# A change to a kernel

A Trainium2 kernel in raw Bass. Each change is traced through the code before it is run; then its result is given, and at the end why.

## The inputs

From the reference program:

~~~python
kernel_name = 'mk_gnn_resnorm_d1_gnn_r8_3df9fb'
_drawn_inputs = setup_inputs
def setup_inputs(seed: int=0):
    np.random.seed(seed)
    _w = jnp.asarray
    def _rec_inputs():
        import jax
        import jax.numpy as jnp
        _gk = jax.random.key(seed)
        x = -0.0006008 + 1.001 * jax.random.normal(jax.random.fold_in(_gk, 1), (6250, 128), jnp.float32)
        src = jax.random.randint(jax.random.fold_in(_gk, 2), (100000,), 0, 6250, jnp.int32)
        dst = jax.random.randint(jax.random.fold_in(_gk, 3), (100000,), 0, 6250, jnp.int32)
        _o = jnp.argsort(dst, stable=True)
        src = src[_o]
        dst = dst[_o]
        edge_attr_128 = 0.000167468 + 1.0002 * jax.random.normal(jax.random.fold_in(_gk, 11), (100000, 128), jnp.float32)
        return (x, src, dst, edge_attr_128)
    x, src, dst, edge_attr_128 = _rec_inputs()
    def _L0_gnn_setup():
        import jax, jax.numpy as jnp
        import numpy as np
        N_NODES = 2500
        N_EDGES = 40000
        D = 128
        LN_EPS = 1e-05
        key = jax.random.key(seed)
        k1, k2, k3, k4 = jax.random.split(key, 4)
        x = jax.random.normal(k1, (N_NODES, D), dtype=jnp.float32)
        edge_index = jax.random.randint(k2, (2, N_EDGES), 0, N_NODES, dtype=jnp.int64)
        edge_attr = jax.random.normal(k3, (N_EDGES, D), dtype=jnp.float32)
        W = jax.random.normal(k4, (3 * D, D), dtype=jnp.float32) / np.sqrt(3 * D)
        b = jnp.zeros((D,), dtype=jnp.float32)
        gamma = jnp.ones((D,), dtype=jnp.float32)
        beta = jnp.zeros((D,), dtype=jnp.float32)
        return {'x': x, 'edge_index': edge_index, 'edge_attr': edge_attr, 'W': W, 'b': b, 'gamma': gamma, 'beta': beta}
    _L0_gnn_all = _L0_gnn_setup()
    _L0_gnn_in = {k: v for k, v in _L0_gnn_all.items() if k in ('W', 'b', 'gamma', 'beta')}
    del _L0_gnn_all
    return {'x': x, 'src': src, 'dst': dst, 'edge_attr_128': edge_attr_128, 'L0_gnn_W': _L0_gnn_in['W'], 'L0_gnn_b': _L0_gnn_in['b'], 'L0_gnn_gamma': _L0_gnn_in['gamma'], 'L0_gnn_beta': _L0_gnn_in['beta']}
def setup_inputs(seed=0):
    import zlib
    import numpy as np
    out = dict(_drawn_inputs(seed))
    spreads = {'L0_gnn_b': (0.0, 0.1), 'L0_gnn_gamma': (1.0, 0.2), 'L0_gnn_beta': (0.0, 0.1)}
    factors = {}
    for name, (base, spread) in spreads.items():
        noise = np.random.default_rng([zlib.crc32(name.encode()), seed]).standard_normal(out[name].shape)
        drawn = base * np.exp(spread * noise) if base else spread * noise
        out[name] = jnp.asarray(drawn.astype(out[name].dtype))
    for name, factor in factors.items():
        out[name] = (out[name] * factor).astype(out[name].dtype)
    return out
~~~

## The kernel

This version passes the check below. Parts that the changes do not touch are left out, as marked.

~~~python
import concourse.bass as bass
from concourse import mybir
from contextlib import ExitStack
F32 = mybir.dt.float32
BF16 = mybir.dt.bfloat16
I32 = mybir.dt.int32
ALU = mybir.AluOpType
ACT = mybir.ActivationFunctionType
AX = mybir.AxisListType
P = 128
D = 128
LN_EPS = 1e-5
COLS = 8
GE = P * COLS
HALF = GE // 2
# ... lines 16 to 18 left out
UJ = UNIT // P
# ... lines 20 to 27 left out
WR = 3 * WN
DU = 7
DV = 8
DC = 16
def bass_gnn_resnorm(nc, x, src, dst, edge, W, b, gamma, beta, out):
# ... lines 33 to 36 left out
    NG = -(-E // GE)
    OVER = NG * GE - E
    C = NG * COLS
# ... lines 40 to 73 left out
    with ctx:
        def sb(name, shape, dt=F32):
            return ctx.enter_context(nc.sbuf_tensor(name, shape, dt))
        def sem(name):
            return ctx.enter_context(nc.semaphore(name))
        def sems(name, n):
            return [sem(f"{name}{i}") for i in range(n)]
        bank = [ctx.enter_context(nc.psum_tensor(f"bank{i}", [P, 512], F32)) for i in range(8)]
# ... lines 82 to 88 left out
        before = sb("before", [P, P], BF16)
# ... lines 90 to 96 left out
        more = sb("more", [P, NB])
        w_mean = sb("w_mean", [P, 3])
        wc = sb("wc", [P, 3, D])
# ... lines 100 to 143 left out
        sums = room[:, 0:SUMS].rearrange("p (t c) -> p t c", t=NB)
# ... lines 145 to 171 left out
        only = small[:, at2:at2 + 4 * NB].rearrange("p (c b) -> p c b", c=4)
# ... lines 173 to 189 left out
        DM = DU * DC
# ... lines 191 to 203 left out
        eT = [turn[:, h * HALF:(h + 1) * HALF] for h in range(2)]
# ... lines 205 to 212 left out
        same = prod[:].rearrange("p j b -> p (j b)").bitcast(BF16)
# ... lines 214 to 237 left out
        CH = 7
# ... lines 239 to 248 left out
        yshift = y_small[:, NB * 10:NB * 11]
        B_BANK = (6, 7, 0, 1)
        E_BANK, H_BANK, T_BANK, A_BANK, O_BANK = 1, 2, 4, 5, 7
        ranks_early = bank[0][:, 0:BK]
        ranks_ps = bank[T_BANK][:, 384:384 + BK]
        turned = bank[T_BANK][:].bitcast(BF16)[:, 0:SJ * P]
        iota_ps = bank[T_BANK][:, 256:256 + P]
        o_ps = [bank[k][:, 0:2 * ROW].rearrange("p (v c) -> p v c", v=2) for k in (O_BANK, 0)]
        s_iota = sem("iotas_made")
        s_zero = sem("pool_constants_made")
        s_const = sem("dve_constants_made")
        s_idx_in = sem("src_loaded")
        s_dst_in = sem("dst_loaded")
        s_w = sem("weights_loaded")
        s_v = sem("gamma_loaded")
        s_vb = sem("other_vectors_loaded")
        s_x = sems("x_part_loaded", 6)
        s_xl = sem("x_last_loaded")
        s_dve = sem("dve_chain")
        s_wc = sem("weights_centred")
        s_bias = sem("bias_centred")
        s_idx_f = sem("indices_as_float")
        s_idx_t = sem("indices_turned")
        s_col = sem("index_columns_read")
        s_digit = sem("block_digits_made")
        s_dcnt = sem("digits_counted")
        s_spread = sem("digit_counts_spread")
        s_tot = sem("blocks_totalled")
        s_fold = sem("fold_tables_made")
        s_cc = sem("columns_counted")
        s_ccr = sem("column_counts_copied")
        s_pc = sem("columns_of_a_group_added")
        s_pt = sem("group_counts_spread")
        s_cnt = sem("edges_counted")
        s_dup = sem("repeats_counted")
        s_cnt_r = sem("counts_read")
        s_cum = sem("counts_summed")
        s_base = sem("starts_made")
        s_win = sem("windows_found")
        s_wbc = sem("windows_turned")
        s_wi = sem("windows_known")
        s_near = sem("window_offsets_made")
        s_near_st = sem("window_offsets_stored")
        s_xt = sem("x_turned")
        s_xc = sem("xT_copied")
        s_bm = sem("b_multiplied")
        s_bhi = sem("b_high_made")
        s_br = sem("b_high_taken_off")
        s_bmid = sem("b_mid_made")
        s_brr = sem("b_mid_taken_off")
        s_blo = sem("b_low_made")
        s_tab = sems("b_stored", 4)
        s_pads = sem("pads_known")
        s_fill = sem("odd_pads_filled")
        s_l0 = sem("units_by_group_known")
        s_lt = sem("units_by_group_turned")
        s_lr = sem("unit_of_each_place_known")
        s_lb = sem("unit_of_each_place_spread")
        s_fill0 = sem("even_pads_filled")
        s_l1 = sem("list_rows_made")
        s_l2 = sem("list_rows_picked")
        s_l3 = sem("list_entries_made")
        s_l4 = sem("list_entries_turned")
        s_list = sem("list_made")
        s_am = sem("a_multiplied")
        s_ahi = sem("a_high_made")
        s_ar = sem("a_high_taken_off")
        s_amid = sem("a_mid_made")
        s_arr = sem("a_mid_taken_off")
        s_alo = sem("a_low_made")
        s_ready = sem("summing_rooms_cleared")
        s_iota_ps = sem("iota_in_psum")
        s_rbase = sem("rank_bases_made")
        s_turn = sem("pool_turns")
        e_ready = sems("e_loaded", RING)
        e_turned = sem("e_turned")
        eT_ready = sem("eT_copied")
        w_ready = sems("window_loaded", RING)
        n_ready = sems("window_offsets_loaded", RING)
        b_sum = sem("b_parts_added")
        hdt_made = sem("dst_selectors_made")
        hot_made = sem("block_onehot_made")
        h_done = sem("edges_multiplied")
        rank_mm = sem("ranks_summed")
        rank_read = sem("ranks_read")
        rank_sum = sem("ranks_reduced")
        pos_ready = sem("positions_made")
        lo_ready = sem("node_numbers_staged")
        st_ready = sem("rows_staged")
        st_free = sems("rows_scattered", RING)
        dst_t = sem("dst_turned")
        dsti_ready = sem("dst_indices_made")
        b_ready = sems("b_rows_gathered", RING)
        hs_ready = sems("hs_loaded", HS_RING)
        n_sel = sem("selectors_made")
        n_selT = sem("selectors_turned")
        n_selTc = sem("selT_copied")
        n_a = sem("a_rows_selected")
        n_pre = sem("pre_made")
        n_ssq = sem("squares_summed")
        n_std = sem("std_made")
        n_rs = sem("rstd_made")
        n_msg = sem("messages_made")
        n_o = sem("messages_summed")
        n_run = sem("runs_made")
        f_gain = sem("sums_times_gain")
        f_px = sem("x_and_lift_added")
        f_eb = sem("edges_times_lift")
        f_add = sem("terms_added")
        f_st = sem("final_stats")
        f_mv = sem("final_mean_and_variance")
        f_sd = sem("final_std")
        f_sc = sem("final_scales")
        f_ya = sem("act_final_rows")
        f_yd = sem("dve_final_rows")
        f_out = sem("output_stored")
        FIRST_REPEATS = 14
        COUNT_BANK = (7, 4)
        NCC = -(-(C // DC) // 4)
        FOLD_AT, A_AT, LIST_AT = (NCC + 1) // 2, 7, 8
        RANKS_AT = LIST_AT // 2 + 6
        assert 2 * RANKS_AT <= LEAD and A_AT + NQ <= LEAD - 2 and LIST_AT + 10 <= LEAD - FETCH and FOLD_AT < LIST_AT
        U0 = 5
        U1 = (NG - 1) // RING - 1
        def below(n, d, lim):
            return isinstance(n, int) and n + d < lim
        def group_trips(eng, step):
            for g in range(RING * U0):
                step(g, g % RING, g // RING)
            with eng.Fori(U0, U1) as u:
                for k in range(RING):
                    step(u * RING + k, k, u)
            for g in range(RING * U1, NG):
                step(g, g % RING, g // RING)
        def every_group(step):
            for g in range(NG):
                step(g, g % RING, g // RING)
        def pair_of(g, h):
            s = 2 * g + h - LEAD
            return s, s % HS_RING, s // HS_RING * 2, s // HS_RING
        def pair_trips(eng, step):
            whole = FUSED // HS_RING
            for s in range(-4, HS_RING):
                step(s, s % HS_RING, s // HS_RING * 2, s // HS_RING, lambda lag, s=s: s + lag >= 0)
            with eng.Fori(1, whole) as i:
                for c in range(HS_RING):
                    step(i * HS_RING + c, c, i * 2, i, lambda lag: True)
            for s in range(whole * HS_RING, FUSED):
                step(s, s % HS_RING, s // HS_RING * 2, s // HS_RING, lambda lag: True)
        def drain_trips(eng, n_trips, step):
            first = LOOPED // PAIRS
            for s in range(FUSED, LOOPED):
                step(s, s % HS_RING, s // HS_RING * 2, None, lambda lag: True)
            with eng.Fori(first, n_trips + (first - 1)) as i:
                for c in range(PAIRS):
                    step(i * PAIRS + c, c, i, None, lambda lag: True)
            for t in range(-PAIRS, 3):
                step((n_trips + first) * PAIRS + t, t % PAIRS, n_trips + first + t // PAIRS, None, lambda lag, t=t: t + lag < 0)
        HS_TURN = FUSED + FETCH
        hs_first = [next(m for m in range(HS_TURN, HS_TURN + PAIRS) if m % PAIRS == k) for k in range(PAIRS)]
        hs_base = [len(range(k, HS_TURN, HS_RING)) - hs_first[k] // PAIRS for k in range(PAIRS)]
        def hs_at(s, c, q, r, lag):
            if isinstance(s, int):
                m = s + lag
                if m < HS_TURN:
                    return m % HS_RING, m // HS_RING + 1
# ... lines 415 to 446 left out
        def _(sp):
# ... lines 448 to 560 left out
            for c in range(NCH):
                lo, hi = c * CH, (c + 1) * CH
# ... lines 563 to 567 left out
                if c < NCH - 1:
                    sp.dma_start(out_v[:, lo:hi, :], y2[:, lo:hi, :]).then_inc(f_out, 16)
                else:
                    sp.dma_start(out_v[:, lo:hi - 1, :], y2[:, lo:hi - 1, :]).then_inc(f_out, 16)
# ... lines 572 to 635 left out
        def _(pe):
            pe.wait_ge(s_const, 1)
            pe.wait_ge(s_iota, 12)
            def turn_indices(v, banks):
                for j in range(COLS):
                    o = bank[banks[j // 4]][:, 0:4 * NG].rearrange("p (j g) -> p j g", j=4)
                    mm = pe.transpose(o[:, j % 4, :], idx_f[:, v, j // 4 * HALF + j % 4:(j // 4 + 1) * HALF:4], ident[0:NG, 0:NG])
                return mm
            def x_turn(q):
# ... lines 645 to 651 left out
                for t in range(n):
                    mm = pe.transpose(bank[4 + q % 2][:, t * P:(t + 1) * P], x_in[:, 4 * q + t, :], ident[:])
                mm.then_inc(s_xt, 1)
            def b_mult(q):
# ... lines 656 to 659 left out
                for t in range(n):
                    mm = pe.matmul(bank[B_BANK[q % 4]][:, t * D:(t + 1) * D], xT[:, (4 * q + t) * P:(4 * q + t + 1) * P], wc[:, 1, :],
                                   start=(t == 0), stop=False, skip_group_check=True)
                mm.then_inc(s_bm, 1)
            def b_minus_high(q):
                n = min(4, NB - 4 * q)
                pe.wait_ge(s_bhi, q + 1)
                pe.matmul(bank[B_BANK[q % 4]][:, 0:n * D], minus_bf[:], b_st[:, q % 4, 0:n, 0, :], start=False, stop=False,
                          skip_group_check=True).then_inc(s_br, 1)
            def b_minus_mid(q):
                n = min(4, NB - 4 * q)
                pe.wait_ge(s_bmid, q + 1)
                pe.matmul(bank[B_BANK[q % 4]][:, 0:n * D], minus_bf[:], b_st[:, q % 4, 0:n, 1, :], start=False, stop=True,
                          skip_group_check=True).then_inc(s_brr, 1)
            def count_digits():
                pe.wait_ge(s_digit, 1)
                pe.wait_ge(s_col, 1)
                for t in range(C // DC):
                    mm = pe.matmul(bank[2][0:DM, 0:DV * DC], from_u[:, t, :, :].rearrange("p u c -> p (u c)"), has_v[:, :, t * DC:(t + 1) * DC],
                                   start=(t == 0), stop=(t == C // DC - 1))
                mm.then_inc(s_dcnt, 1)
            def count_columns(i):
# ... lines 682 to 684 left out
                for t in range(4 * i, min(4 * i + 4, C // DC)):
                    mm = pe.matmul(o[:, t % 4 * DV * DC:(t % 4 + 1) * DV * DC], from_u[:, t, :, :].rearrange("p u c -> p (u c)"),
                                   has_v[:, :, t * DC:(t + 1) * DC], start=True, stop=True)
                mm.then_inc(s_cc, 1)
            def add_columns():
                pe.wait_ge(s_ccr, NCC)
                pe.wait_ge(s_fold, 1)
                for c in range(DC):
                    mm = pe.matmul(bank[O_BANK][0:2 * DU, 0:C // DC * DV], fold[:, c, :, :].rearrange("p o u -> p (o u)"),
                                   by_col[:, :, :, c], start=(c == 0), stop=(c == DC - 1))
                mm.then_inc(s_pc, 1)
            def count_groups():
                pe.wait_ge(s_pt, 1)
                for v in range(DV):
                    mm = pe.matmul(bank[T_BANK][0:NG, v:DU * DV:DV], by_pair[:, v, :, :].rearrange("p t o -> p (t o)"), u_of,
                                   start=True, stop=True)
                mm.then_inc(s_cnt, 1)
# ... lines 702 to 730 left out
            pe.matmul(ranks_early, ones_f[0:1, :], start[0:1, :], start=True, stop=False, skip_group_check=True)
            def ranks(g, k):
                pe.wait_ge(hot_made, g + 1)
                if not below(g, 0, 1):
                    pe.wait_ge(rank_read, g)
                    for j in range(COLS):
                        pe.matmul(ranks_early, not_before[:], hot[slot(k, -1)][:, j, :], start=False, stop=False, skip_group_check=True)
                for j in range(COLS):
                    mm = pe.matmul(ranks_early, before[:], hot[k][:, j, :], start=False, stop=(j == COLS - 1), skip_group_check=True)
                mm.then_inc(rank_mm, 1)
            def ranks_from_base(g, k):
# ... lines 742 to 746 left out
                pe.matmul(ranks_ps, ident[0:NG, g:g + 1].to_broadcast([NG, P]), cum[0:NG, :], start=True, stop=False, skip_group_check=True)
                for j in range(COLS):
                    mm = pe.matmul(ranks_ps, before[:], hot[k][:, j, :], start=False, stop=(j == COLS - 1), skip_group_check=True)
                mm.then_inc(rank_mm, 1)
            def turn_edges(g, k, u, h):
# ... lines 752 to 754 left out
                    pe.wait_ge(eT_ready, 2 * g + h)
                for t in range(4):
                    j = 4 * h + t
                    mm = pe.transpose(bank[E_BANK][:, t * P:(t + 1) * P], e_sb[:, k, j * D:(j + 1) * D], ident[:])
                mm.then_inc(e_turned, 1)
            def a_mult(q):
                n = min(4, NB - 4 * q)
                if q == 0:
                    pe.wait_ge(s_bias, 1)
                    pe.wait_ge(s_dup, 1)
                if q >= 2:
                    pe.wait_ge(s_alo, q - 1)
                for t in range(n):
                    pe.matmul(bank[A_BANK + q % 2][:, t * D:(t + 1) * D], xT[:, (4 * q + t) * P:(4 * q + t + 1) * P], wc[:, 0, :],
                              start=(t == 0), stop=False, skip_group_check=True)
                pe.matmul(bank[A_BANK + q % 2][:, 0:n * D].rearrange("p (t d) -> p t d", t=n), ones_f[0:1, :],
                          bc[0:1, :].unsqueeze(1).to_broadcast([1, n, D]), start=False, stop=False, skip_group_check=True).then_inc(s_am, 1)
            def a_minus_high(q):
                n = min(4, NB - 4 * q)
                pe.wait_ge(s_ahi, q + 1)
                pe.matmul(bank[A_BANK + q % 2][:, 0:n * D], minus_bf[:], tabA[:, 4 * q:4 * q + n, 0, :], start=False, stop=False,
                          skip_group_check=True).then_inc(s_ar, 1)
            def a_minus_mid(q):
                n = min(4, NB - 4 * q)
                pe.wait_ge(s_amid, q + 1)
                pe.matmul(bank[A_BANK + q % 2][:, 0:n * D], minus_bf[:], tabA[:, 4 * q:4 * q + n, 1, :], start=False, stop=True,
                          skip_group_check=True).then_inc(s_arr, 1)
            def turn_units():
                pe.wait_ge(s_l0, 1)
                pe.matmul(bank[T_BANK][0:1, 0:NR], t_now, ident[0:NR, 0:NR], start=True, stop=True).then_inc(s_lt, 1)
            def spread_places():
                pe.wait_ge(s_lr, 1)
                pe.matmul(bank[T_BANK][:, 0:NLIST], ones_f[0:1, :], r_row, start=True, stop=True)
                for c in range(4):
                    mm = pe.matmul(bank[O_BANK][:, c:c + 1], r_row[:, c * P:(c + 1) * P], ones_f[0:1, 0:1], start=True, stop=True)
                mm.then_inc(s_lb, 1)
            def pick_rows():
                pe.wait_ge(s_l1, 1)
                for c in range(4):
                    mm = pe.matmul(bank[T_BANK][:, c * 2 * NB:(c + 1) * 2 * NB], chosen[:, c * P:(c + 1) * P], put, start=True, stop=True)
                mm.then_inc(s_l2, 1)
            def turn_entries():
                pe.wait_ge(s_l3, 1)
                for v in range(2):
                    for c in range(4):
                        mm = pe.matmul(bank[(T_BANK, O_BANK)[v]][0:1, c * P:(c + 1) * P], ent[:, v, c:c + 1], ident[:], start=True, stop=True)
                mm.then_inc(s_l4, 1)
            regs = [pe.alloc_register(f"pe_blk{v}") for v in range(2)]
            def sum_tile(s, c, jj, fused=False):
                kk, o = sel_at(s, c, -2, fused), o_ps[o_at(s, c, -2)]
                if jj == 0:
                    pe.wait_ge(n_msg, s - 1)
                    if not below(s, -3, 1):
                        pe.wait_ge(n_run, 2 * (s - 3))
                mm = pe.matmul(o[:, jj // UJ, :], sel[kk][:, jj, :], msg_room[:, o_at(s, c, -2), jj, :],
                               start=(jj % UJ == 0), stop=(jj % UJ == UJ - 1))
                if jj == SJ - 1:
                    mm.then_inc(n_o, 1)
            def sum_pair(s, c):
                for jj in range(SJ):
                    sum_tile(s, c, jj)
            def turn_selectors(s, c, fused=False):
                pe.wait_ge(n_sel, s + 2)
                if not below(s, 1, 1):
                    pe.wait_ge(n_selTc, s + 1)
                for j in range(SJ):
                    mm = pe.transpose(turned[:, j * P:(j + 1) * P], sel_top[sel_at(s, c, 1, fused)][:, j, :], ident_bf[:])
                mm.then_inc(n_selT, 1)
            def select_tile(s, c, at, jj):
                b2 = (c + 1) % 2
                if jj == 0:
                    pe.wait_ge(n_selTc, s + 2)
                    if not below(s, 1, 2):
                        pe.wait_ge(n_pre, s)
                for part in range(3):
                    mm = pe.matmul(bank[A_BANK + b2][:, jj * D:(jj + 1) * D], selT[b2][:, jj * P:(jj + 1) * P],
                                   tabA[:, bass.ds(at[jj // UJ], 1), part, :], start=(part == 0), stop=(part == 2))
                if jj == SJ - 1:
                    mm.then_inc(n_a, 1)
            def select_a(s, c, at):
# ... lines 835 to 853 stand in the diff
                    for t in range(4):
                        pick_t = hot_dT[k % 2][0:WR, (4 * h + t) * P:(4 * h + t + 1) * P]
                        mm = pe.matmul(bank[H_BANK + h][:, t * D:(t + 1) * D], pick_t, win[0:WR, k, h, :], start=False, stop=(t == 3),
                                       skip_group_check=True)
                    mm.then_inc(h_done, 1)
                ranks(0, 0)
                def step(g, k, u):
                    for h in range(2):
                        s, c, q, r = pair_of(g, h)
                        if not below(s, 1, 0):
                            if below(s, 0, 0):
                                pe.wait_ge(s_list, 1)
                                pe.wait_ge(s_alo, NQ)
                            at = entry(pe, regs, blk_i, s + 1, NB - 1)
                        summing, selecting = not below(s, -2, 0), not below(s, 1, 0)
                        if g > 0:
                            turn_edges(g, k, u, h)
                        elif h == 0:
                            first_edges(0)
                            first_edges(1)
                        t = 2 * g + h
                        if A_AT < t <= A_AT + NQ:
                            a_minus_high(t - A_AT - 1)
                        if summing:
                            for jj in range(SJ):
                                sum_tile(s, c, jj, True)
                        if selecting:
                            pe.wait_ge(n_sel, s + 2)
                        if h == 0 and g + 1 < RANKS_AT:
                            ranks(g + 1, slot(k, 1))
                        elif h == 0 and g + 1 < NG:
                            ranks_from_base(g + 1, slot(k, 1))
                        if selecting:
                            turn_selectors(s, c, True)
                        edges_times_w(g, k, h)
                        if selecting:
                            select_a(s, c, at)
                        for i in range(2 * t, min(2 * t + 2, NCC)):
                            count_columns(i)
                        if t == FOLD_AT:
                            add_columns()
                        if t == FOLD_AT + 1:
                            count_groups()
                        if t == LIST_AT + 1:
                            sum_counts()
                        if t == LIST_AT + 3:
                            turn_units()
                        if t == LIST_AT + 5:
                            spread_places()
                        if t == LIST_AT + 7:
                            pick_rows()
                        if t == LIST_AT + 9:
                            turn_entries()
                        if A_AT < t <= A_AT + NQ:
                            a_minus_mid(t - A_AT - 1)
                        if A_AT <= t < A_AT + NQ:
                            a_mult(t - A_AT)
                every_group(step)
            with pe.Else():
                pe.wait_ge(s_idx_f, 2)
                pe.wait_ge(s_col, 1)
                turn_indices(1, (2, 3)).then_inc(dst_t, 1)
                for i in range(NCC):
                    count_columns(i)
                add_columns()
                count_groups()
                sum_counts()
                turn_units()
                spread_places()
                pick_rows()
                turn_entries()
                for q in range(NQ):
                    a_mult(q)
                    a_minus_high(q)
                    a_minus_mid(q)
                ranks(0, 0)
                def step(g, k, u):
                    for h in range(2):
                        turn_edges(g, k, u, h)
                        if h == 0 and not (isinstance(g, int) and g == NG - 1):
# ... lines 934 to 939 left out
                        for t in range(4):
                            mm = pe.matmul(bank[H_BANK + h][:, t * D:(t + 1) * D], eT[h][:, t * P:(t + 1) * P], wc[:, 2, :],
                                           start=True, stop=True)
                        mm.then_inc(h_done, 1)
# ... lines 944 to 964 left out
            for c in range(NCH):
                lo, mid, hi = c * CH, c * CH + 4, (c + 1) * CH
# ... lines 967 to 969 left out
                pe.matmul(first[:], ident[:], x_in[:, lo:mid, :], start=True, stop=False)
                pe.matmul(second[:, 0:(hi - mid) * D], ident[:], x_in[:, mid:hi, :], start=True, stop=False)
                pe.wait_ge(f_eb, c + 1)
                pe.matmul(first[:], ident[:], y2[:, lo:mid, :], start=False, stop=True)
                pe.matmul(second[:, 0:(hi - mid) * D], ident[:], y2[:, mid:hi, :], start=False, stop=True).then_inc(f_px, 1)
        @block.scalar
        def _(act):
# ... lines 977 to 1010 left out
            def copy_edges(g, h):
# ... lines 1012 to 1014 left out
                nc.scalar.copy(eT[h], bank[E_BANK][:]).then_inc(eT_ready, 1)
            def stage_rows(g, k, h):
                act.wait_ge(h_done, 2 * g + h + 1)
                nc.scalar.copy(stage[:, k, 4 * h:4 * h + 4, 0:D],
                               bank[H_BANK + h][:].rearrange("p (t d) -> p t d", t=4)).then_inc(st_ready, 1)
# ... lines 1020 to 1104 left out
            for c in range(NCH + STD_LAG):
# ... lines 1106 to 1110 left out
                if d >= 0:
                    act.wait_ge(f_mv, d + 1)
                    lo, hi = d * CH, (d + 1) * CH
                    nc.scalar.activation(ystd[:, lo:hi], ymv[:, lo:hi, 1], ACT.Sqrt, bias=eps[:]).then_inc(f_sd, 1)
# ... lines 1115 to 1121 left out
        def _(dve):
# ... lines 1123 to 1144 left out
            def repeats(lo, hi):
                for d in range(1, COLS):
                    m = COLS - d
                    eq = same[:, 0:(hi - lo) * m].rearrange("p (g j) -> p g j", j=m)
                    link(nc.vector.tensor_tensor(eq, hv[:, lo:hi, d:COLS], hv[:, lo:hi, 0:m], ALU.is_equal))
                    link(nc.vector.tensor_tensor(dv[:, lo:hi, d:COLS], dv[:, lo:hi, d:COLS], eq, ALU.add))
# ... lines 1151 to 1157 left out
            for o in range(2):
                half = slice(o * COLS, (o + 1) * COLS)
# ... lines 1160 to 1167 left out
            link(nc.vector.tensor_tensor(wc[:], w_sb, w_mean[:].unsqueeze(2).to_broadcast([P, 3, D]), ALU.subtract))
# ... lines 1169 to 1171 left out
            nc.vector.tensor_tensor(wc[:], wc[:], sgn[:].unsqueeze(1).to_broadcast([P, 3, D]), ALU.mult).then_inc(s_wc, 1)
# ... lines 1173 to 1205 left out
            halves = idx_f[:, 1, :].rearrange("g (h e) -> g h e", h=2)
            nc.vector.tensor_reduce(w_high[:], halves, AX.X, ALU.max)
            link(nc.vector.tensor_reduce(w_low[:], halves, AX.X, ALU.min))
# ... lines 1209 to 1275 left out
            QUARTER = (NG - FIRST_REPEATS) // 2
            blocks_ps = bank[A_BANK][:, 0:QUARTER * COLS].rearrange("p (g j) -> p g j", j=COLS)
            def blocks_to_psum(part):
                lo = FIRST_REPEATS + part * QUARTER
                dve.wait_ge(s_blo, NQ)
                link(nc.vector.tensor_copy(blocks_ps, hv[:, lo:lo + QUARTER, :]))
            def later_repeats(part, d):
                lo = FIRST_REPEATS + part * QUARTER
                m, now = COLS - d, slice(lo, lo + QUARTER)
# ... lines 1285 to 1351 left out
            def clear_sums(i):
                lo, hi = i * NB // 4, (i + 1) * NB // 4
                nc.vector.memset(sums[:, lo:hi, :], 0.0).then_inc(s_ready, 1)
# ... lines 1355 to 1487 left out
            with dve.Else():
# ... lines 1489 to 1521 left out
                def step(g, k, u):
# ... lines 1523 to 1536 left out
                    for h in range(2):
# ... lines 1538 to 1545 left out
                        nc.vector.tensor_tensor(stage[:, k, 4 * h:4 * h + 4, 0:D],
                                                bank[H_BANK + h][:].rearrange("p (t d) -> p t d", t=4),
# ... lines 1548 to 1584 left out
            for c in range(NCH + 1):
                if c < NCH:
                    dve.wait_ge(f_px, c + 1)
                    dve.wait_ge(f_gain, c + 1)
                    for v, (lo, hi) in enumerate(((c * CH, c * CH + 4), (c * CH + 4, (c + 1) * CH))):
                        yc = y[:, lo:hi, :]
                        terms = bank[Y_BANKS[c % 2][v]][:, 0:(hi - lo) * D].rearrange("p (t d) -> p t d", t=hi - lo)
# ... lines 1592 to 1600 left out
                if c > 0:
                    lo, hi = (c - 1) * CH, c * CH
                    dve.wait_ge(f_sd, c)
                    link(nc.vector.reciprocal(yrstd[:, lo:hi], ystd[:, lo:hi]))
                    nc.vector.scalar_tensor_tensor(yshift[:, lo:hi], ymv[:, lo:hi, 0], -1.0, yrstd[:, lo:hi],
                                                   ALU.mult, ALU.mult).then_inc(f_sc, 1)
                    if c - 1 not in ACT_CHUNKS:
                        for t in range(lo, hi):
# ... lines 1609 to 1631 left out
~~~

## The check

Each version is built for the chip and then run in the instruction-level simulator with its race detector on. The run must end, and the outputs must be finite and agree with the reference within bounds. A version can fail by a data race, a semaphore race, a deadlock, NaN or inf, wrong values, a read of memory that it has not written, or a refusal by the build. The simulator fills memory that was never written with NaN and refuses most reads of bytes that still belong to an earlier tile. The race detector takes semaphore waits and drains, with what follows from them, as order. Queue order serves between TensorE's matmuls and transposes, except in the row-tile case below; on another engine it does not order a compute instruction's write after an earlier compute instruction's read, whatever the distance. It also counts as data races, when nothing orders them, two engines on one PSUM bank and 32-partition quadrant, reads included; two matmuls from different row tiles of one tiling mode into one bank and quadrant; and two Pool instructions in which different Q7 cores both read or both write the same 16 partitions, the cores being counted from each operand's start partition. A wait on an engine's compute instruction covers its earlier compute instructions. Most reads of SBUF or PSUM bytes last written under another tensor's name are refused, padding included.

## Change 1, to the kernel above

~~~diff
--- before.py
+++ after.py
@@ -835,19 +835,21 @@
                 for jj in range(SJ):
                     select_tile(s, c, at, jj)
             with pe.If_eq(groups_without_window(pe), 0):
+                def half_products(h):
+                    for lo in range(0, P, P // 2):
+                        rows_of = slice(lo, lo + P // 2)
+                        for t in range(4):
+                            pe.matmul(bank[H_BANK + h][:, t * D:(t + 1) * D], eT[h][rows_of, t * P:(t + 1) * P], wc[rows_of, 2, :],
+                                      start=(lo == 0 and t == 0), stop=False, skip_group_check=True)
                 def first_edges(h):
                     turn_edges(0, 0, 0, h)
                     pe.wait_ge(eT_ready, h + 1)
-                    for t in range(4):
-                        pe.matmul(bank[H_BANK + h][:, t * D:(t + 1) * D], eT[h][:, t * P:(t + 1) * P], wc[:, 2, :],
-                                  start=(t == 0), stop=False, skip_group_check=True)
+                    half_products(h)
                 def edges_times_w(g, k, h):
                     if not below(g, 0, 1):
                         pe.wait_ge(eT_ready, 2 * g + h + 1)
                         pe.wait_ge(st_ready, 2 * g + h - 1)
-                        for t in range(4):
-                            pe.matmul(bank[H_BANK + h][:, t * D:(t + 1) * D], eT[h][:, t * P:(t + 1) * P], wc[:, 2, :], start=(t == 0), stop=False,
-                                      skip_group_check=True)
+                        half_products(h)
                     if h == 0:
                         pe.wait_ge(hdt_made, g + 1)
                         pe.wait_ge(w_ready[k], g // RING * 32 + 32)
~~~

### Trace

1. The diff, hunk by hunk.
- New helper `half_products(h)`: loops `lo` over 0 and 64 and `t` over 0..3. It reads `eT[h][rows_of, t*P:(t+1)*P]` and `wc[rows_of, 2, :]` and writes `bank[H_BANK + h][:, t*D:(t+1)*D]` (banks 2 and 3), with `start=(lo == 0 and t == 0)`. It adds no semaphore.
- `first_edges(h)`: four K=128 matmuls become `half_products(h)`. The wait on `eT_ready` stays.
- `edges_times_w`: the same replacement. The waits on `eT_ready` and `st_ready` stay.

2. Which branch runs? The change sits under `pe.If_eq(groups_without_window(pe), 0)`. The body of `groups_without_window` is left out and is not guessed at. The inputs sort `dst`, with 100000 edges over 6250 nodes, 16 per node, so a half group of 512 edges covers about 32 neighbouring nodes. A narrow window suits such data, which points to this branch running. The branch is built in either case.

3. Operand legality. With `P = 128`, `rows_of` is 0:64, then 64:128. The stationary operand is [64, 128] from partition 0 or 64, and the moving operand is [64, 128] from the same partition. The output is [128, 128] fp32 in PSUM from partition 0, 512 bytes inside one bank. The Trainium skill, "TensorE: Matmul & The Clock Gate", states that the row position of a tile follows the start partition of both SBUF operands and may be 0, 32, 64 or 96. Both starts are on that list and agree between operands, so a build refusal is not expected.

4. Who writes what is read? `nc.scalar.copy(eT[h], bank[E_BANK][:]).then_inc(eT_ready, 1)` writes all 128 partitions. `first_edges(0)` waits for 1 and `first_edges(1)` for 2. At g=1, h=0 the wait is 3, and at g=97, h=1 (`NG` = 98) it is 196. `wc` is fully written by the line that increments `s_wc`. The halves together read exactly the bytes the old matmuls read, under the same names and at the same place in the queue.

5. Accumulation, by hand for g=0, h=0, bank 2.
- lo=0, t=0: `start=True` clears the written-bits of the whole bank on all four quadrants and writes columns 0:128.
- lo=0, t=1..3: the bits are clear, so columns 128:512 are overwritten and their bits set.
- lo=64, t=0..3: the bits are set, so the second half is added.
- The `pick_t` matmuls with `start=False` add later.

In issue order the sum equals the old 128-row contraction, up to fp32 rounding. The flags are right for any trip, since each call opens with one `start=True`.

6. Semaphore counts. No increment or wait is added or removed. `h_done` still rises once per half on the last `pick_t` matmul, and `stage_rows` waits for `2*g + h + 1`. `st_ready >= 2*g + h - 1` still frees the bank: 1 at g=1, h=0, and 194 at g=97, h=1. No hang or semaphore race arises from these counts.

7. Are the two halves ordered against each other? The matmul at lo=0, t=3 runs on the 64-row tile at row 0 and writes bank 2, partitions 0:128. The next instruction, lo=64, t=0, runs on the 64-row tile at row 64 and writes bank 2, partitions 0:128. These are two row tiles of one tiling mode, in one bank and in all four quadrants. Inside `half_products` there is no `then_inc`, `wait_ge` or drain between the two values of `lo`. Queue order is the only link, and the check excludes it across row tiles. The Trainium skill, "PSUM — Partial Sum Buffer", warns that different row tiles must not reach one bank at the same time, that software has to synchronise them, and that disjoint columns do not help. Here lo=64, t=0 also adds onto the very columns that lo=0, t=0 wrote. The pair is unordered, and it is first met in `first_edges(0)`.

8. Does any wait nearby close it? `pe.wait_ge(eT_ready, h + 1)` precedes both halves and covers neither. The waits on `hdt_made` and `w_ready[k]` come after both. None lies between the two tiles. The same pair recurs in bank 3 in `first_edges(1)` and in every later half group.

9. Remaining neighbours. The `pick_t` matmuls read rows `0:WR` and write the same bank after the row-64 tile. `WN` is left out, so their tiling mode is unknown. They come later than the pair of step 7 in any case. The `Else` branch is unchanged.

10. Weighing. The operands look legal, the flags give the right sum, and the counts hold. The unsynchronised row-tile pair in bank 2 is present on every schedule once the windowed branch runs, at group 0, before any output is compared. The forecast is a data race between the row-0 and row-64 matmuls of `half_products`.

Verdict before the run: it fails with a data race (chance of passing: 5 in 100).

### Result

The version failed with a data race.

~~~text
PsumBankConflict: PSUM bank conflict (core 0): PE WRITE(bank2) and the earlier PE WRITE(bank2) both use PSUM bank 2, partitions 0-31, and nothing orders them: the earlier instruction is PE instruction #200 and engine PE is only synchronized with PE instructions through #196. PSUM collision: two Tensor Engine matmuls from different row tiles (stationary operands at SBUF partitions 0 and 64, tiling mode 64x128) write the same PSUM bank quadrant (partitions 0-127 and 0-127) without ordering. The PE array runs different row tiles of one tiling mode concurrently; on trn2 this is NRT error 1004 (PSUM_COLLISION) at 4 or more fp32 columns per matmul and silently wrong sums at 1-2 columns.
Prior Instruction I-13363 :  PE Matmult out=[dt.float32@bank2_set+384:[[512, 128], [1, 128]]] in=[dt.float32@wc_set+256:[[384, 64], [1, 128]], dt.float32@turn_set+384:[[2848, 64], [1, 128]]] start_tensor_calc=False stop_tensor_calc=False tile_size=(64, 128) tile_position=(0, 0) 
Current Instruction I-13364 :  PE Matmult out=[dt.float32@bank2_set:[[512, 128], [1, 128]]] in=[dt.float32@wc_set+24832:[[384, 64], [1, 128]], dt.float32@turn_set+182272:[[2848, 64], [1, 128]]] start_tensor_calc=False stop_tensor_calc=False tile_size=(64, 128) tile_position=(64, 0) 
~~~

## Trying a fix

Step 7 found this fault. The prior I-13363 is its lo=0, t=3 matmul (tile position 0, bank2 columns from 384); the current I-13364, #200, is lo=64, t=0. PE is synchronised only through #196, so a completion wait must stand between the halves.

~~~diff
--- before.py
+++ after.py
@@ -330,4 +330,5 @@
         hot_made = sem("block_onehot_made")
         h_done = sem("edges_multiplied")
+        top_done = sem("top_rows_multiplied")
         rank_mm = sem("ranks_summed")
         rank_read = sem("ranks_read")
@@ -836,19 +837,22 @@
                     select_tile(s, c, at, jj)
             with pe.If_eq(groups_without_window(pe), 0):
-                def half_products(h):
+                def half_products(g, h):
                     for lo in range(0, P, P // 2):
                         rows_of = slice(lo, lo + P // 2)
                         for t in range(4):
-                            pe.matmul(bank[H_BANK + h][:, t * D:(t + 1) * D], eT[h][rows_of, t * P:(t + 1) * P], wc[rows_of, 2, :],
-                                      start=(lo == 0 and t == 0), stop=False, skip_group_check=True)
+                            mm = pe.matmul(bank[H_BANK + h][:, t * D:(t + 1) * D], eT[h][rows_of, t * P:(t + 1) * P], wc[rows_of, 2, :],
+                                           start=(lo == 0 and t == 0), stop=False, skip_group_check=True)
+                        if lo == 0:
+                            mm.then_inc(top_done, 1)
+                            pe.wait_ge(top_done, 2 * g + h + 1)
                 def first_edges(h):
                     turn_edges(0, 0, 0, h)
                     pe.wait_ge(eT_ready, h + 1)
-                    half_products(h)
+                    half_products(0, h)
                 def edges_times_w(g, k, h):
                     if not below(g, 0, 1):
                         pe.wait_ge(eT_ready, 2 * g + h + 1)
                         pe.wait_ge(st_ready, 2 * g + h - 1)
-                        half_products(h)
+                        half_products(g, h)
                     if h == 0:
                         pe.wait_ge(hdt_made, g + 1)
~~~

The wait for top_done covers all four row-0 matmuls before row 64 starts. Its counts run 1, 2 in first_edges, then 3 to 196; each later increment follows the previous wait, so neither a hang nor a semaphore race should arise. One more semaphore should fit. The remaining risk is pick_t: with WR at most 64 it could be a row-0 tile of the same mode, but a window of some 32 nodes in three parts makes WR likely above 64. Chance of passing: 88 in 100.

The patched version passed the check.

The run confirms the `top_done` wait as a cure in the simulator (the patched version was not run on a chip). It adds no surplus order, but gives up overlap between the two row tiles of each half group, keeping the split. One slip in the try: it calls the current I-13364 #200, but "the earlier instruction is PE instruction #200", so #200 is I-13363. Its forecast guessed at the left-out `WN`; the pass bears out only that `pick_t` needed no added wait here.

## Why change 1 failed

The message states the deciding rule: row tiles of one tiling mode run concurrently and must not write one bank quadrant unordered. The Trainium skill, "PSUM — Partial Sum Buffer", agrees and leaves the synchronisation to software. The old lines contracted all 128 rows on one row tile, where queue order served.

On a chip, the same page reports error 1004 at four or more fp32 columns per matmul, and these write 128 (not run on a chip).

The trace in hindsight. Step 7 decided it. Step 2 inferred the branch without the left-out `groups_without_window`; the message's 64x128 tiles show that the branch ran, and that the build accepted the operands of step 3. Step 9 left open whether `pick_t` would also collide. The patched version adds no wait between the row-64 tile and those matmuls (the waits on `hdt_made` and `w_ready[k]` stood there before) and passes, so the check finds no second collision there; the value of `WN` stays unprinted. The patched version keeps the same `start` flags, which supports step 5 in the simulator.

To carry over. When two matmuls run on different row tiles of one tiling mode, as the partition slices of a split contraction can, check whether they write the same PSUM bank and quadrant. If they do, look for a semaphore wait or a drain that puts the completion of the earlier one before the start of the later one, because TensorE queue order does not cover this pair.
